# A change to a kernel

A Trainium2 kernel in raw Bass for eight cores. Each change is traced through the code before it is run; then its result is given, and at the end why.

## The inputs

From the reference program:

~~~python
kernel_name = 'mk_conv_preact_d2_conv_nhwc192_r2_f5de6b'
~~~

The reference program's inputs, by name, type and shape, before any split over the cores:

~~~text
x: float32 [16, 32, 32, 96]
L0_conv_Wq: float32 [96, 8, 32]
L0_conv_bq: float32 [8, 32]
L0_conv_Wk: float32 [98, 8, 32]
L0_conv_bk: float32 [8, 32]
L0_conv_Wv: float32 [98, 8, 32]
L0_conv_bv: float32 [8, 32]
L0_conv_Wo: float32 [8, 32, 96]
L0_conv_bo: float32 [96]
L1_conv_A: float32 [96, 96]
L1_conv_Bv: float32 [96]
L1_conv_Cv: float32 [96]
L1_conv_Dv: float32 [96]
L1_conv_res_scale: float32 [1]
~~~

## The kernel

This version passes the check below. Parts that the changes do not touch are left out, as marked.

~~~python
import concourse.bass as bass
from concourse import mybir
from contextlib import ExitStack
def after(eng, semaphore, count):
    if count > 0:
        eng.wait_ge(semaphore, count)
def scan_pieces(chunks, length, groups, ends_first):
    pieces, place, last = [], {}, length - 1
    def piece(name, powers, c0, c1, j, shift, src_j, *needs):
        place[name] = len(pieces)
        pieces.append((powers, c0, c1, j, shift, src_j, max([place[n] + 1 for n in needs], default=0)))
    def inside(c):
        return f"inside{next(n for n, (c0, c1) in enumerate(groups) if c0 <= c < c1)}.{last}"
    def end(c, powers):
        before = inside(0) if c == 1 else f"end{c - 1}"
        piece(f"end{c}", powers, c, c + 1, length - len(powers), 1, last, before, *([inside(c)] if inside(c) in place else []))
    for j in range(1, length):
        for n, (c0, c1) in enumerate(groups):
# ... lines 19 to 31 left out
def pieces_through(pieces, chunk):
    return max(n for n, p in enumerate(pieces) if p[1] <= chunk < p[2]) + 1
def conv_attention_scan(nc, ins, out, shape, heads, depth, groups):
    B, H, W, C = shape
    f32 = mybir.dt.float32
    ALU, ACT, AX = mybir.AluOpType, mybir.ActivationFunctionType, mybir.AxisListType
    P = 128
    N_TOK = H * W
    HP, WP = H + 2, W + 2
    BR, BC = 4, 8
    KR, KC = BR + 2, BC + 2
    NB, NQ, NK, KPAD = W // BC, BR * BC, KR * KC, 64
    STRIPS = H // BR
    SLOTS = B * STRIPS
    HG = heads // 2
    QC = NB * NQ
    CA = C + 3
    NSEQ = H + W + 2
    CHUNK = 4
    CHUNKS = H // CHUNK
    HALF = H // 2
    MEMBERS = C // groups
# ... lines 54 to 63 stand in the diff
    x_v = ins["x"].rearrange("b h w c -> b (h w c)").rearrange("b (p n) -> b p n", p=P)
    y_v = out.rearrange("b h w c -> b (h w c)").rearrange("b (p n) -> b p n", p=P)
    PLACES = ("early", "mid", "late", "end")
    JOBS = {(-1, n): job for n, job in enumerate([("XT", 0, 0), ("XT", 0, 1), ("G1", 0), ("K", 0, 0, 0), ("K", 0, 0, 1)])}
# ... lines 68 to 75 stand in the diff
    def done_at(job):
        return [JOBS[at] for at in ORDER].index(job) + 1
    def drains_to(job):
        return sum(drained_by_act(JOBS[at]) == drained_by_act(job) for at in ORDER[:done_at(job)])
    ctx = ExitStack()
    with ctx:
        def sb(name, dims, dt=f32):
            return ctx.enter_context(nc.sbuf_tensor(name, dims, dt))
        def pb(name, banks=1):
            return ctx.enter_context(nc.psum_tensor(name, [P, 512 * banks], f32))
        def sem(name):
            return ctx.enter_context(nc.semaphore(name))
        fixed_in = sb("fixed_in", [P, P + KPAD])
# ... lines 89 to 95 stand in the diff
        rows_in = sb("rows_in", [2, heads * depth + W + H])
        wv_rows, pos = rows_in[:, 0:heads * depth], rows_in[:, heads * depth:]
        wv_pos = sb("wv_pos", [P, 2, 2])
        drift = sb("drift", [2, C])
        lines = sb("lines", [C, W + H])
        fixed = sb("fixed", [C, N_TOK])
        powers = sb("powers", [C, 6, C])
        made_vecs = sb("made_vecs", [C, 2])
        A1, T1, A2, T2, A3, A4 = range(6)
        POWER = {1: A1, 2: A2, 3: A3, 4: A4}
        vecs = sb("vecs", [C, 5])
        bvec, cvec, dvec, res_vec, bovec = (vecs[:, n:n + 1] for n in range(5))
        drvec, minus_b = made_vecs[:, 0:1], made_vecs[:, 1:2]
        by_token = sb("by_token", [P, 2, NJ * C])
        x_cm = sb("x_cm", [C, N_TOK])
        xp = sb("xp", [CA, 2, HP * WP])
        x_res = sb("x_res", [C, 2, N_TOK])
# ... lines 113 to 122 stand in the diff
        probs = sb("probs", [P, 2, heads, KPAD])
        pt_sb = sb("pt_sb", [P, 2, HG, NB, NQ])
        o_sb = sb("o_sb", [P, 2, heads * depth])
        ot_sb = sb("ot_sb", [P, 2, 2, QC])
        x1 = sb("x1", [C, 2, N_TOK])
        STATS2 = 4
        stats2 = sb("stats2", [C, 2, STATS2, 6])
        gn2 = sb("gn2", [C, 2, 4])
        mean2 = gn2[:, :, 0:1]
        blank = sb("blank", [P, P])
# ... lines 133 to 138 left out
        direct = sb("direct", [C, 2, 2, H])
        weighed_lines = sb("weighed_lines", [C, 2, H])
        own = sb("own", [C, 2, N_TOK])
        weighed = sb("weighed", [C, 2, N_TOK])
        y_cm = sb("y_cm", [C, 2, NJ, P])
        score_ps = pb("score_ps", 2)
        score_banks = [score_ps[:, 0:512], score_ps[:, 512:1024]]
        pt_ps, op_ps, qt_ps, scan_ps, v_ps, job_ps = (pb(n) for n in ("pt_ps", "op_ps", "qt_ps", "scan_ps", "v_ps", "job_ps"))
        SCAN_BANKS = [[scan_ps], [v_ps, score_banks[0], qt_ps, score_banks[1]]]
        OUT_BANKS = [[job_ps, pt_ps], [qt_ps, op_ps]]
        LAST = SLOTS - 1
# ... lines 150 to 153 left out
        def heads_of(g):
            return slice(0, heads) if g is None else slice(HG * g, HG * g + HG)
        def pairs_of(g):
            return range(HG) if g is None else range(HG // 2 * g, HG // 2 * (g + 1))
        def scores_of(g):
            banks = score_ps[:, :].rearrange("p (r h k) -> p r h k", r=2, k=KPAD)[:, :, 0:HG, 0:NK]
# ... lines 160 to 168 left out
            return qt_ps[:, 2 * QC:4 * QC] if g is None else pt_bank(g)
        def proj_bank(s):
            return v_ps[0:C, 0:QC] if s in (LAST - 2, LAST) else op_ps[0:C, 3 * QC:4 * QC]
        NORM_ROWS = [(0, 2 * BR + 1), (2 * BR + 1, H)]
        BANK_OF = {("XT", 0, 1): score_banks[0], ("K", 0, 0, 1): pt_ps, ("K", 0, 1, 1): scan_ps} | {("K", 1, part, 1): scan_ps for part in range(len(K_ROWS[1]))}
        masked, scored, maxed, shifted, exped, recipd = (sem(n) for n in ("masked", "scored", "maxed", "shifted", "exped", "recipd"))
        ones_made = sem("ones_made")
        transposed, pt_ready, pv_done, o_ready = (sem(n) for n in ("transposed", "pt_ready", "pv_done", "o_ready"))
# ... lines 177 to 183 stand in the diff
        stats2_done, averaged2, guarded2, rstd2 = (sem(n) for n in ("stats2_done", "averaged2", "guarded2", "rstd2"))
        members_made = sem("members_made")
        g2_done = sem("g2_done")
        in_dve = [sem("in_dve0"), sem("in_dve1")]
        in_pool = [sem("in_pool0"), sem("in_pool1")]
        in_act = [sem("in_act0"), sem("in_act1")]
        scan_mm = [sem("scan_mm0"), sem("scan_mm1")]
        scan_add = [sem("scan_add0"), sem("scan_add1")]
# ... lines 192 to 209 left out
        pos_in = [sem("pos_in0"), sem("pos_in1")]
        values_zeroed, pads_zeroed, borders_zeroed = (sem(n) for n in ("values_zeroed", "pads_zeroed", "borders_zeroed"))
        blank_zeroed = sem("blank_zeroed")
        DRIFT_IN, SCAN_IN = 80, 32
        drift_done, drift_made, lines_made, fixed_made = (sem(n) for n in ("drift_done", "drift_made", "lines_made", "fixed_made"))
        dr_made = sem("dr_made")
        xp_img = [xp[:, i, :].rearrange("p (h w) -> p h w", w=WP) for i in range(2)]
        def key_part(i, part, keys):
            r0, n = K_ROWS[i][part]
            return keys.rearrange("p (r w) -> p r w", w=WP)[:, r0:r0 + n, :]
# ... lines 220 to 233 stand in the diff
            return act_drained if drained_by_act(job) else dve_drained
        def by_head(scores):
            return scores.rearrange("p (h k) -> p h k", k=KPAD)
        def pair_at(j):
            return 2 * (j % 2) + j // 2
        def columns(i, t0, t1):
            return state[:, i].rearrange("c a j n -> c (a j) n")[:, t0:t1, 0:W]
        def rows(i, t0, t1):
            return state[:, i].rearrange("c a j n -> c (a j) n")[:, t0:t1, W:W + H]
        def diagonal(i, k):
            return state[:, i].rearrange("c a j n -> c (a j) n")[:, :, W + H + k]
        POOL_CHUNKS = [[(0, 4), (4, 8)], [(0, 2), (2, 4), (4, 6)]]
        DVE_CHUNKS = (6, 8)
        POOL_ROWS = H // 2
        ALONG_CHUNKS = [[(0, 4), (4, 8)], [(0, 2), (2, 4), (4, 6), (6, 7), (7, 8)]]
        def diagonals(i):
            return state[:, i].rearrange("c a j n -> c n (a j)")[:, W + H:W + H + 2]
        LINES = [slice(0, (W + 1) * (H - 1) + 1, W + 1), slice(W - 1, (W - 1) * H + 1, W - 1)]
        SCAN_GROUPS = [(0, 3), (3, 6), (6, 8)]
        PIECES = [scan_pieces(CHUNKS, CHUNK, [(0, 4), (4, 8)], False), scan_pieces(CHUNKS, CHUNK, SCAN_GROUPS, True)]
        SCAN_FROM = SLOTS - 4
        SCAN_AT = [(SCAN_FROM, 3)] + [(s, k) for s in (SLOTS - 3, SLOTS - 2) for k in range(4)]
        TAIL_PIECES = range(len(SCAN_AT), len(PIECES[0]))
        NORM2_SLOT = STRIPS + 2
# ... lines 258 to 263 left out
        ROUNDS = [[(T1, None, A1)], [(A2, T1, A1), (T2, A1, T1)], [(A3, T1, A2), (A4, T2, A2)]]
        POWER_SLOT = 3
        block = ctx.enter_context(nc.Block())
        def chunk_rows(c0, c1):
            return slice(W * CHUNK * c0, W * CHUNK * c1)
# ... lines 269 to 272 left out
        def by_rows(ap):
            return ap.rearrange("c (h q j) -> c h q j", q=W // NJ, j=NJ)
        def y_half(i, u):
            n = NJ // 2
            return y_cm[:, i].rearrange("c j (h q) -> c h q j", q=W // NJ)[:, :, :, n * u:n * u + n]
# ... lines 278 to 281 left out
        def _(sp):
            sp.dma_start(ident, ins["constants"][:, 0:P]).then_inc(norm_in, 16)
            half = slice(NJ // 2 * C, NJ * C)
            sp.dma_start(by_token[:, 0, half], x_v[0][:, half]).then_inc(x_halves[1], 16)
            sp.dma_start(weights[:, :, :].rearrange("c k n -> c (k n)"), ins["weights"]).then_inc(weights_in, 16)
            sp.dma_start(xp[C:CA, 0, :], ins["pos_k"]).then_inc(pos_in[0], 16)
            for r in range(2):
                sp.dma_start(wv_rows[:, P * r:P * r + P].rearrange("c (g n) -> c g n", g=2), ins["rows"][:, 0:heads * depth].rearrange("c (g r n) -> c r g n", g=2, r=2)[:, r])\
                    .then_inc(drift_in, 16)
            sp.dma_start(pos, ins["rows"][:, heads * depth:]).then_inc(drift_in, 16)
            for hg in range(2):
                sp.dma_start(wo[2 * depth * hg:2 * depth * (hg + 1)], ins["wo"].rearrange("(r n) (g c) -> n g r c", r=2, g=2)[:, hg]).then_inc(drift_in, 16)
            sp.dma_start(fixed_in[:, P:], ins["constants"][:, P:]).then_inc(mask_in, 16)
            sp.dma_start(vecs[:, :], ins["vectors"]).then_inc(scan_in, 16)
# ... lines 296 to 313 stand in the diff
                    sp.wait_ge(out_copied[i], u + 1)
                    half = slice(NJ // 2 * C * u, NJ // 2 * C * (u + 1))
                    sp.dma_start(y_v[i][:, half], by_token[:, i, half]).then_inc(stored, 16)
            sp.wait_ge(stored, 16 * 4)
        @block.tensor
        def _(pe):
            def scores(s):
                i, n = divmod(s, STRIPS)
                pe.wait_ge(q_ready, s + 1)
                after(pe, masked, s)
                needed = next(p for p, (r0, rows_) in enumerate(K_ROWS[i]) if BR * n + KR <= r0 + rows_)
                for hg in range(2):
                    pe.wait_ge(drained(("K", i, needed, hg)), drains_to(("K", i, needed, hg)))
                    for r in range(2):
                        part = slice(2 * depth * r, 2 * depth * (r + 1))
                        for b in range(NB):
# ... lines 330 to 337 stand in the diff
                after(pe, ot_ready, s - 3)
                pe.wait_ge(xp_ready, 2 * i + (1 if n < 2 else 2))
                src = xp_img[i][:, 1 + BR * n:1 + BR * n + BR, 1:W + 1].rearrange("p r (b c) -> p b r c", c=BC)
                for hg in range(2):
# ... lines 342 to 357 stand in the diff
                after(pe, pt_ready, s)
                if g == 1:
                    pe.wait_ge(drained(JOBS[ORDER[-1]]), drains_to(JOBS[ORDER[-1]]))
                for j in pairs_of(g):
                    src = probs[:, s % 2, 2 * j:2 * j + 2, :].rearrange("p h k -> p (h k)")
                    done = nc.tensor.transpose(pt_bank(g)[:, P * j:P * j + P], src, ident)
                done.then_inc(transposed, 1)
            def weighted(s, g=None):
                pe.wait_ge(v_loaded[s % VALUE_BUFS], loads_of(s))
                pe.wait_ge(pt_ready, count(s, g))
                if g is None:
                    after(pe, o_ready, s)
                    after(pe, x1_ready, s - 1)
                else:
                    pe.wait_ge(masked, count(s, g))
                for j in pairs_of(g):
                    for b in range(NB):
                        done = nc.tensor.matmul(o_bank(g)[NQ * b:NQ * b + NQ, 2 * DS * j:2 * DS * (j + 1)],
                                                pt_sb[:, s % 2, j, b, :], v_sb[:, s % VALUE_BUFS, b, :, pair_at(j), :], start=True, stop=True)
                done.then_inc(pv_done, 1)
            def turn(s, g=None):
                pe.wait_ge(o_ready, count(s, g))
                if g is None:
                    after(pe, ot_ready, s)
                    pe.wait_ge(q_ready, min(s + 4, SLOTS))
                for half in range(2) if g is None else [g]:
                    done = nc.tensor.transpose(ot_bank(g)[:, QC * half:QC * half + QC], o_sb[:, s % 2, P * half:P * half + P], ident)
                done.then_inc(turned, 1)
            def project(s):
                after(pe, x1_ready, s if s != LAST else LAST - 1)
                if s < LAST - 2:
                    pe.wait_ge(o_ready, s + 2)
                if s == LAST - 2:
                    pe.wait_ge(v_ready, len(V_SLOTS))
                if s == LAST - 1:
                    pe.wait_ge(o_ready, LAST)
                for half in range(2):
                    if half in halves(s) or half == 0:
                        pe.wait_ge(ot_ready, s + 1 + half)
                    done = nc.tensor.matmul(proj_bank(s), wo[:, half, :], ot_sb[:, s % 2, half, :],
                                            start=(half == 0), stop=(half == 1))
                done.then_inc(projected, 1)
            def group_statistics(bank, stats):
                stats = stats[:, :, :].rearrange("c k n -> c (k n)")
                n = stats.shape[1]
                for m in range(MEMBERS):
                    done = nc.tensor.matmul(bank[0:C, n * m:n * m + n], members[:, m, :], stats, start=True, stop=True)
                return done
            def run_job(job):
                bank = BANK_OF.get(job, job_ps)
                if job[0] == "XT":
                    i, u = job[1:]
                    for j in range(NJ // 2):
                        jj = u * (NJ // 2) + j
                        done = nc.tensor.transpose(bank[0:C, P * j:P * j + P], by_token[:, i, C * jj:C * jj + C], ident)
                elif job[0] == "K":
                    _, i, part, hg = job
                    done = nc.tensor.matmul(key_bank(i, part, bank), wk[:, P * hg:P * hg + P], key_part(i, part, xp[:, i, :]), start=True, stop=True)
                else:
                    done = group_statistics(bank, stats1 if job[0] == "G1" else stats2[:, job[1]])
                done.then_inc(job_done, 1)
            def job_slot(s, where):
# ... lines 420 to 433 left out
                elif job[0] == "G2":
                    pe.wait_ge(stats2_done, STATS2 * (i + 1))
                elif job[0] == "K":
                    pe.wait_ge(xp_ready, 2 * i + 2)
                run_job(job)
            def power_round(r):
# ... lines 440 to 443 left out
                for n, (_, left, right) in enumerate(ROUNDS[r]):
                    dst = scan_ps[0:C, C * n:C * n + C]
                    if left is None:
                        done = nc.tensor.transpose(dst, powers[:, right, :], ident[0:C, 0:C])
                    else:
                        done = nc.tensor.matmul(dst, powers[:, left, :], powers[:, right, :], start=True, stop=True)
                done.then_inc(power_done, 1)
            def scan_product(i, p):
# ... lines 452 to 462 left out
                after(pe, scan_add[i], max(needs, p - nb + 1))
                for j, power in enumerate(terms):
                    done = nc.tensor.matmul(scan_bank(i, p)[:, :, j, :], powers[:, POWER[power], :], state[:, i, c0 - shift:c1 - shift, src_j, :],
                                            start=True, stop=True)
                done.then_inc(scan_mm[i], 1)
            def out_transposes(i, u):
                pe.wait_ge(y_ready[i], u + 1)
                after(pe, y_pool, i * u)
                for j in range(NJ // 2):
                    done = nc.tensor.transpose(OUT_BANKS[i][u][:, C * j:C * j + C], y_cm[:, i, u * (NJ // 2) + j, :], ident[0:C, 0:C])
                done.then_inc(out_done[i], 1)
            def keep_busy(n, bank):
                for _ in range(n):
                    nc.tensor.matmul(bank[:, 0:P], blank[:, :], blank[:, :], start=True, stop=True)
# ... lines 477 to 489 left out
            for g in range(2):
                done = nc.tensor.transpose((op_ps, qt_ps)[g][:, 0:2], wv_rows[:, P * g:P * g + P], ident[0:2, 0:2])
            done.then_inc(drift_done, 1)
            keep_busy(2, pt_ps)
            pe.wait_ge(drift_made, 1)
            for g in range(2):
                done = nc.tensor.matmul(scan_ps[0:2, 0:C], wv_pos[:, g, :], wo[:, g, :], start=(g == 0), stop=(g == 1))
            done.then_inc(drift_done, 1)
            keep_busy(1, pt_ps)
            pe.wait_ge(weights_in, 16)
            pe.wait_ge(pos_in[0], 16)
            pe.wait_ge(borders_zeroed, 1)
            pe.wait_ge(xp_ready, 1)
# ... lines 503 to 508 stand in the diff
                for k in pieces_at(s, 0):
                    scan_product(0, k)
                scores(s)
                for k in pieces_at(s, 1):
                    scan_product(0, k)
                for m in pairs_at(s)[:-1]:
                    values(m)
# ... lines 516 to 521 left out
                if s + 1 < SLOTS:
# ... lines 523 to 526 left out
                job_slot(s, "early")
                job_slot(s, "mid")
# ... lines 529 to 562 left out
            keep_busy(3, job_ps)
            for p in range(len(PIECES[1])):
                scan_product(1, p)
            for u in range(2):
                out_transposes(0, u)
            keep_busy(12, scan_ps)
            for u in range(2):
# ... lines 570 to 583 stand in the diff
                nc.scalar.activation(pr, pr, ACT.Exp, scale=SCALE).then_inc(exped, 1)
            def q_copy(s):
                after(act, scored, s - 1)
# ... lines 587 to 600 stand in the diff
                act.wait_ge(transposed, count(s, g))
                j0, j1 = pairs_of(g)[0], pairs_of(g)[-1] + 1
                nc.scalar.activation(pt_sb[:, s % 2, j0:j1].rearrange("p j b q -> p (j b q)"), pt_bank(g)[:, P * j0:P * j1], ACT.Copy)\
                    .then_inc(pt_ready, 1)
            def ot_copy(s, g=None):
                after(act, projected, s - 1)
                act.wait_ge(turned, count(s, g))
                h0, h1 = (0, 2) if g is None else (g, g + 1)
                nc.scalar.activation(ot_sb[:, s % 2, h0:h1].rearrange("p g q -> p (g q)"), ot_bank(g)[:, QC * h0:QC * h1], ACT.Copy).then_inc(ot_ready, 1)
            def drain_job(job):
                bank = BANK_OF.get(job, job_ps)
                act.wait_ge(job_done, done_at(job))
                if job[0] == "XT":
                    u = job[2]
                    dst = x_cm[:, :].rearrange("c (p j) -> c p j", j=NJ)[:, :, u * (NJ // 2):(u + 1) * (NJ // 2)]
                    src = bank[0:C, :].rearrange("c (j p) -> c p j", p=P)
                    nc.scalar.activation(dst, src, ACT.Copy).then_inc(act_drained, 1)
                else:
                    _, i, part, hg = job
                    for e in range(2):
                        done = nc.scalar.activation(key_part(i, part, k_bd[:, i, hg, e, :]), key_bank(i, part, bank), ACT.Copy, scale=parity[:, e:e + 1])
                    done.then_inc(act_drained, 1)
            def job_slot(s, where):
                job = JOBS.get((s, where), ("none",))
                if job[0] not in ("XT", "K") or not drained_by_act(job):
                    return
                if job == ("XT", 1, 0):
                    act.wait_ge(xp_ready, 2)
                    act.wait_ge(res_ready, 1)
                drain_job(job)
            def scan_inputs(i, t0, t1):
                act.wait_ge(scale2, i + 1)
                tokens = x1[:, i, :].rearrange("c (h w) -> c h w", w=W)
                nc.scalar.activation(rows(i, t0, t1).rearrange("c w h -> c h w"), tokens[:, :, t0:t1], ACT.Identity, bias=b_bv[:, i, :], scale=s_bv[:, i, :])\
# ... lines 635 to 638 left out
            def weigh_down(i, c0, c1):
                act.wait_ge(scan_add[i], pieces_through(PIECES[i], c1 - 1))
                after(act, down_pool[0], i * len(POOL_CHUNKS[0]))
                dst = weighed[:, 0, chunk_rows(c0, c1)].rearrange("c (h w) -> c h w", w=W)
                nc.scalar.activation(dst, down(i, c0, c1), ACT.Copy, scale=cvec).then_inc(down_weighed[i], 1)
            def weigh_along(i, c0, c1):
                act.wait_ge(scan_add[i], len(PIECES[i]) if c1 == CHUNKS else pieces_through(PIECES[i], c1 - 1))
                after(act, y_ready[0], 2 * i)
                dst = weighed[:, 1, :].rearrange("c (h w) -> c w h", w=W)[:, CHUNK * c0:CHUNK * c1, :]
                nc.scalar.activation(dst, rows(i, CHUNK * c0, CHUNK * c1), ACT.Copy, scale=cvec).then_inc(along_weighed[i], 1)
            def out_copy(i, u):
                act.wait_ge(out_done[i], u + 1)
                n = NJ // 2 * C
                nc.scalar.activation(by_token[:, i, u * n:u * n + n], OUT_BANKS[i][u][:, 0:n], ACT.Copy).then_inc(out_copied[i], 1)
            half = slice(0, NJ // 2 * C)
# ... lines 654 to 658 left out
            act.wait_ge(drift_done, 1)
            for g in range(2):
                done = nc.scalar.activation(wv_pos[:, g, :], (op_ps, qt_ps)[g][:, 0:2], ACT.Copy)
            done.then_inc(drift_made, 1)
            act.wait_ge(drift_done, 2)
            nc.scalar.activation(drift[:, :], scan_ps[0:2, 0:C], ACT.Copy, scale=-1.0).then_inc(drift_made, 1)
            act.wait_ge(pos_in[0], 16)
            act.wait_ge(borders_zeroed, 1)
# ... lines 667 to 682 stand in the diff
                    scan_inputs(0, 0, HALF)
                    scan_inputs(0, HALF, H)
                for m in pairs_at(s)[:-1]:
                    v_copy(m)
                if s + 1 < SLOTS:
                    q_copy(s + 1)
                job_slot(s, "early")
                job_slot(s, "mid")
# ... lines 691 to 710 left out
            nc.scalar.activation(weighed_lines[:, :, :], diagonals(0), ACT.Copy, scale=cvec).then_inc(line_terms[0], 1)
# ... lines 712 to 716 left out
            for n, chunks in enumerate(POOL_CHUNKS[1]):
# ... lines 718 to 726 left out
        def _(dve):
            def add_mask(s, g=None):
                after(dve, transposed, s - 1)
                dve.wait_ge(scored, s + 1)
                nc.vector.tensor_tensor(by_bank(probs[:, s % 2, heads_of(g), 0:NK], g), scores_of(g), by_bank(mask[:, heads_of(g)], g), ALU.add)\
                    .then_inc(masked, 1)
            def maxima(s, g=None):
                dve.wait_ge(masked, count(s, g))
                after(dve, shifted, s - 1)
                nc.vector.tensor_reduce(mx[:, s % 2, heads_of(g)], probs[:, s % 2, heads_of(g), 0:NK], AX.X, ALU.max).then_inc(maxed, 1)
            def normalize_heads(s, g=None):
                order = "p (h d) -> p h d"
                by_heads = o_bank(g)[:, 0:heads * DS].rearrange(order, d=DS)[:, heads_of(g)]
                dve.wait_ge(pv_done, count(s, g))
                nc.vector.reciprocal(rsum[:, s % 2, heads_of(g)].unsqueeze(2), by_heads[:, :, depth:DS]).then_inc(recipd, 1)
                after(dve, turned, s - 1)
                dve.wait_ge(recipd, count(s, g))
                o_heads = by_heads[:, :, 0:depth]
                nc.vector.tensor_tensor(o_sb[:, s % 2, :].rearrange(order, d=depth)[:, heads_of(g)], o_heads,
                                        rsum[:, s % 2, heads_of(g)].unsqueeze(2).broadcast_to(list(o_heads.shape)), ALU.mult).then_inc(o_ready, 1)
            def add_residual(s):
                i, n = divmod(s, STRIPS)
# ... lines 749 to 751 left out
                part = slice(BR * W * n, BR * W * (n + 1))
                order = "c (r b k) -> c b r k"
                nc.vector.tensor_tensor(x1[:, i, part].rearrange(order, b=NB, k=BC),
                                        proj_bank(s).rearrange("c (b r k) -> c b r k", b=NB, k=BC),
                                        x_res[:, i, part].rearrange(order, b=NB, k=BC), ALU.add).then_inc(x1_ready, 1)
            def moments2(i, k):
                n = N_TOK // STATS2
                dve.wait_ge(x1_ready, STRIPS * i + (k + 1) * STRIPS // STATS2)
                nc.vector.bn_stats(stats2[:, i, k, :], x1[:, i, n * k:n * k + n]).then_inc(stats2_done, 1)
            def group_moments(gn, bank, parts, averaged, made):
                nc.vector.bn_aggr(gn[:, 0:2], bank[0:C, 0:MEMBERS * parts * 6]).then_inc(averaged[0], 1)
                dve.wait_ge(*averaged)
                nc.vector.tensor_scalar(gn[:, 2:3], gn[:, 1:2], EPS, None, ALU.add).then_inc(made, 1)
            def normalize(i, part):
                r0, r1 = NORM_ROWS[part]
                dve.wait_ge(rstd1, i + 1)
                nc.vector.tensor_scalar(xp_img[i][0:C, 1 + r0:1 + r1, 1:W + 1], x_cm[:, W * r0:W * r1].rearrange("c (h w) -> c h w", w=W),
                                        gn1[:, 0:1], gn1[:, 3:4], ALU.subtract, ALU.mult).then_inc(xp_ready, 1)
            def drain_keys(job):
                _, i, part, hg = job
                bank = BANK_OF.get(job, job_ps)
                dve.wait_ge(job_done, done_at(job))
                r0, n = K_ROWS[i][part]
                dst = k_bd[:, i, hg, :, WP * r0:WP * (r0 + n)]
                nc.vector.tensor_tensor(dst, bank[:, 0:WP * n].unsqueeze(1).broadcast_to([P, 2, WP * n]),
                                        parity[:, :].unsqueeze(2).broadcast_to([P, 2, WP * n]), ALU.mult).then_inc(dve_drained, 1)
            def job_slot(s, where):
                job = JOBS.get((s, where), ("none",))
                if job[0] == "K" and not drained_by_act(job):
                    drain_keys(job)
                elif job[0] in ("G1", "G2"):
                    dve.wait_ge(job_done, done_at(job))
                    gn, parts, made = (gn1, 2, guarded1) if job[0] == "G1" else (gn2[:, job[1], :], STATS2, guarded2)
                    group_moments(gn, job_ps, parts, (dve_drained, drains_to(job)), made)
# ... lines 786 to 792 left out
            def scan_inputs(i, t0, t1):
                dve.wait_ge(scale2, i + 1)
                tokens = x1[:, i, :].rearrange("c (h w) -> c h w", w=W)
                nc.vector.tensor_scalar(columns(i, t0, t1), tokens[:, t0:t1], mean2[:, i, :], s_bv[:, i, :], ALU.subtract, ALU.mult)\
                    .then_inc(in_dve[i], 1)
            def scan_sum(i, p):
                dve.wait_ge(scan_mm[i], p + 1)
                terms, c0, c1, j = PIECES[i][p][:4]
                dst = state[:, i, c0:c1, j:j + len(terms), :]
                nc.vector.tensor_tensor(dst, dst, scan_bank(i, p), ALU.add).then_inc(scan_add[i], 1)
# ... lines 803 to 810 left out
            def add_lines():
# ... lines 812 to 814 left out
                for k, line in enumerate(LINES):
                    nc.vector.tensor_tensor(own[:, 1, line], own[:, 1, line], direct[:, 1, k, :], ALU.add).then_inc(lines_added[1], 1)
            def add_down(i, c0, c1):
                dve.wait_ge(scan_add[i], pieces_through(PIECES[i], c1 - 1))
                dve.wait_ge(own_ready[i], 1)
                part = own[:, i, chunk_rows(c0, c1)].rearrange("c (h w) -> c h w", w=W)
                nc.vector.scalar_tensor_tensor(part, down(i, c0, c1), cvec, part, ALU.mult, ALU.add).then_inc(down_dve, 1)
            def finish(u):
                dve.wait_ge(lines_added[1], 2)
                dve.wait_ge(along_weighed[1], len(ALONG_CHUNKS[1]) - 1 + u)
                part = slice(0, H if u == 0 else POOL_ROWS)
                nc.vector.tensor_tensor(y_half(1, u)[:, part], half_of(weighed[:, 1, :], u)[:, part], half_of(own[:, 1, :], u)[:, part], ALU.add)\
                    .then_inc(y_ready[1], 1)
            def power_copy(r):
                dve.wait_ge(power_done, r + 1)
                first, n = ROUNDS[r][0][0], len(ROUNDS[r])
                assert [x[0] for x in ROUNDS[r]] == list(range(first, first + n))
                nc.vector.tensor_copy(powers[:, first:first + n, :].rearrange("c k n -> c (k n)"), scan_ps[0:C, 0:C * n]).then_inc(power_made, 1)
            nc.vector.memset(blank[:, :], 0.0).then_inc(blank_zeroed, 1)
            dve.wait_ge(norm_in, 16)
            nc.vector.tensor_reduce(parity[:, :], ident.rearrange("p (a e d) -> p e a d", e=2, d=depth), AX.XY, ALU.add).then_inc(parity_made, 1)
            of_group = ident[0:C, 0:C].rearrange("p (g m) -> p m g", m=MEMBERS).unsqueeze(3)
            nc.vector.tensor_copy(members[:, :, :].rearrange("p m (g k) -> p m g k", k=MEMBERS),
                                  of_group.broadcast_to([C, MEMBERS, groups, MEMBERS])).then_inc(members_made, 1)
            for u, bank in enumerate((job_ps, score_banks[0])):
                dve.wait_ge(job_done, u + 1)
                nc.vector.bn_stats(stats1[:, u, :], bank[0:C, :]).then_inc(stats1_done, 1)
            dve.wait_ge(act_drained, drains_to(("XT", 0, 1)))
            dve.wait_ge(job_done, done_at(("G1", 0)))
            group_moments(gn1, job_ps, 2, (dve_drained, drains_to(("G1", 0))), guarded1)
            dve.wait_ge(borders_zeroed, 1)
            normalize(0, 0)
            normalize(0, 1)
# ... lines 848 to 853 stand in the diff
                if s in (4, 5):
                    u = s - 4
                    dve.wait_ge(act_drained, drains_to(("XT", 1, u)))
                    nc.vector.bn_stats(stats1[:, u, :], x_cm[:, :].rearrange("c (p j) -> c p j", j=NJ)[:, :, NJ // 2 * u:NJ // 2 * (u + 1)])\
                        .then_inc(stats1_done, 1)
                if s == 6:
                    dve.wait_ge(borders_zeroed, 2)
# ... lines 861 to 870 left out
                if s == SCAN_FROM:
                    scan_inputs(0, 0, HALF)
                    scan_inputs(0, HALF, H)
# ... lines 874 to 882 left out
                job_slot(s, "early")
                job_slot(s, "mid")
# ... lines 885 to 911 left out
            for n, (c0, c1) in enumerate(SCAN_GROUPS):
# ... lines 913 to 928 left out
        def _(pool):
            def shift(s, g=None):
                pool.wait_ge(maxed, count(s, g))
                scores = probs[:, s % 2, heads_of(g), 0:NK]
                nc.gpsimd.tensor_tensor(scores, scores, mx[:, s % 2, heads_of(g)].unsqueeze(2).broadcast_to(list(scores.shape)), ALU.subtract)\
# ... lines 934 to 936 left out
            def add_down(i, n):
                part = chunk_rows(*POOL_CHUNKS[i][n])
                pool.wait_ge(own_ready[i], 1)
                pool.wait_ge(down_weighed[i], n + 1)
                nc.gpsimd.tensor_tensor(own[:, i, part], own[:, i, part], weighed[:, 0, part], ALU.add).then_inc(down_pool[i], 1)
            def scan_inputs(i):
                pool.wait_ge(scale2, i + 1)
                for k, line in enumerate(LINES[:2 - i]):
                    nc.gpsimd.tensor_scalar(diagonal(i, k), x1[:, i, line], mean2[:, i, :], s_bv[:, i, :], ALU.subtract, ALU.mult)\
                        .then_inc(in_pool[i], 1)
            def own_lines(i):
                pool.wait_ge(scale2, i + 1)
                for k, line in enumerate(LINES):
                    nc.gpsimd.tensor_scalar(direct[:, i, k, :], x1[:, i, line], mean2[:, i, :], s_dr[:, i, :], ALU.subtract, ALU.mult)\
                        .then_inc(line_terms[i], 1)
            def add_lines(source):
                for k, line in enumerate(LINES):
# ... lines 954 to 959 left out
                if i == 1:
                    pool.wait_ge(act_drained, drains_to(("XT", 1, 1)))
                nc.gpsimd.tensor_tensor(x_res[:, i, :], x_cm[:, :], fixed[:, :], ALU.add).then_inc(res_ready, 1)
            nc.gpsimd.memset(minus_half[:, :], -0.5).then_inc(pads_zeroed, 1)
            nc.gpsimd.memset(probs[:, :, :, :], 0.0).then_inc(pads_zeroed, 1)
            nc.gpsimd.memset(xp[0:C, 0, :], 0.0).then_inc(borders_zeroed, 1)
            pool.wait_ge(pads_zeroed, PADS)
# ... lines 967 to 972 stand in the diff
            pool.wait_ge(lines_made, 1)
            of_columns, of_rows = lines[:, 0:W].unsqueeze(1), lines[:, W:W + H].unsqueeze(2)
            nc.gpsimd.tensor_tensor(fixed[:, :].rearrange("c (h w) -> c h w", w=W), of_columns.broadcast_to([C, H, W]),
                                    of_rows.broadcast_to([C, H, W]), ALU.add).then_inc(fixed_made, 1)
            pool.wait_ge(fixed_made, 1)
            for s in range(1, SLOTS):
                for g in halves(s):
# ... lines 980 to 1013 left out
            part = slice(POOL_ROWS, H)
            nc.gpsimd.tensor_tensor(y_half(1, 1)[:, part], half_of(weighed[:, 1, :], 1)[:, part], half_of(own[:, 1, :], 1)[:, part], ALU.add)\
                .then_inc(y_pool, 1)
CORES, GROUPS = 8, 32
def shape_constants(h, w):
# ... lines 1019 to 1023 left out
    mask = _np.full((br * bc, pad), -1e30)
    mask[:, :kr * kc] = _np.where(near.reshape(br * bc, kr * kc), 0, -1e30)
# ... lines 1026 to 1029 left out
    constants = _np.concatenate([_np.eye(128), _np.tile(mask, (w // bc, 1))], axis=1)
    f = lambda v: _np.ascontiguousarray(v, dtype=_np.float32)
    return {"pos_k": f(pos_k.reshape(3, -1)), "pos_q": f(pos_q), "constants": f(constants)}
def kernel(**inputs):
# ... lines 1034 to 1039 left out
    b, h, w, c = given["x"].shape
    heads, depth = given["L0_conv_bq"].shape
    hd = heads * depth
# ... lines 1043 to 1046 left out
    wv, wo = given["L0_conv_Wv"].reshape(-1, hd), given["L0_conv_Wo"].reshape(2, hd // 2, c)
    vectors = [given["L1_conv_Bv"], given["L1_conv_Cv"], given["L1_conv_Dv"], _np.repeat(given["L1_conv_res_scale"], c), given["L0_conv_bo"]]
    shared = {
        "constants": constants["constants"], "pos_k": constants["pos_k"],
        "weights": _np.concatenate([rows_of("k", 0), rows_of("q", 2), rows_of("v", 0)], axis=1),
        "rows": _np.concatenate([wv[c:c + 2], constants["pos_q"]], axis=1),
# ... lines 1053 to 1058 left out
    args = {n.removeprefix("in_"): nc.dram_tensor(n, a.shape, _mybir.dt.from_np(a.dtype), kind="ExternalInput").ap() for n, a in shards[0].items()}
    out = nc.dram_tensor("out_0", (per, h, w, c), _mybir.dt.float32, kind="ExternalOutput").ap()
    conv_attention_scan(nc, args, out, (per, h, w, c), heads, depth, GROUPS)
    r = _run(nc, shards, core_ids=list(range(CORES)))
    return _np.concatenate([r.results[core]["out_0"] for core in range(CORES)], axis=0)
~~~

## The check

Each version is built for the chip and then run in the instruction-level simulator with its race detector on. The run must end, and the outputs must be finite and agree with the reference within bounds. A version can fail by a data race, a semaphore race, a deadlock, NaN or inf, wrong values, a read of memory that it has not written, or a refusal by the build. The simulator fills memory that was never written with NaN and refuses most reads of bytes that still belong to an earlier tile.

## Change 1, to the kernel above

~~~diff
--- before.py
+++ after.py
@@ -54,10 +54,9 @@
     NJ = N_TOK // P
     K_ROWS = [[(0, 6), (6, 8), (14, 10), (24, 10)], [(0, 10), (10, 12), (22, 12)]]
     VALUE_BUFS = 3
-    V_ROWS, V_PAIRS = [(0, 12), (12, 24), (24, HP)], NB // 2
-    V_KEYS = KC * max(r1 - r0 for r0, r1 in V_ROWS)
-    WIN_SLOTS = [-1, 0, 3, 7, 8, 10]
-    V_SLOTS = [0, 1, 1, 2, 4, 5, 7, 8, 9, 10, 11, 12]
+    V_PAIRS = STRIPS // 2
+    V_SLOTS = [0, 1, 2, 5, 8, 9, 10, 12]
+    V_STORES = 4
     EPS, SCALE = 1e-5, float(depth) ** -0.5
     PADS = 2
     assert B == 2 and STRIPS == 8 and H == W
@@ -68,8 +67,8 @@
     JOBS |= {(0, "early"): ("K", 0, 1, 0), (0, "mid"): ("K", 0, 1, 1), (1, "mid"): ("K", 0, 2, 0), (2, "early"): ("K", 0, 2, 1),
              (2, "end"): ("XT", 1, 0), (3, "early"): ("XT", 1, 1), (3, "late"): ("K", 0, 3, 0), (4, "early"): ("K", 0, 3, 1),
              (5, "mid"): ("G1", 1), (7, "early"): ("K", 1, 0, 0), (7, "mid"): ("K", 1, 0, 1),
-             (8, "early"): ("K", 1, 1, 0), (8, "mid"): ("K", 1, 1, 1), (10, "early"): ("K", 1, 2, 0), (10, "mid"): ("K", 1, 2, 1),
-             (11, "early"): ("G2", 0)}
+             (8, "early"): ("K", 1, 1, 0), (9, "early"): ("K", 1, 1, 1), (10, "early"): ("K", 1, 2, 0),
+             (11, "early"): ("G2", 0), (11, "mid"): ("K", 1, 2, 1)}
     ORDER = sorted(JOBS, key=lambda at: (at[0], PLACES.index(at[1]) if at[0] >= 0 else at[1]))
     def drained_by_act(job):
         return job[0] == "XT" or (job[0] == "K" and job[3] == 0)
@@ -89,7 +88,8 @@
         ident = fixed_in[:, 0:P]
         members = sb("members", [C, MEMBERS, C])
         parity = sb("parity", [P, 2])
-        mask = fixed_in[:, P:P + NK].unsqueeze(1).broadcast_to([P, heads, NK])
+        by_column = sb("by_column", [P, NK])
+        mask = by_column[:, :].unsqueeze(1).broadcast_to([P, heads, NK])
         weights = sb("weights", [CA, 3, heads * depth])
         wk, wq, wv = (weights[:, n, :] for n in range(3))
         wo = sb("wo", [P, 2, C])
@@ -113,10 +113,11 @@
         k_bd = sb("k_bd", [P, 2, 2, 2, HP * WP])
         stats1 = sb("stats1", [C, 2, 6])
         gn1 = sb("gn1", [C, 4])
-        xw = sb("xw", [CA, 2, NB, V_KEYS])
         q_sb = sb("q_sb", [P, 2, 2, QC])
         DS = depth + 1
-        v_tok = sb("v_tok", [P, 2, NB, 2, HG, DS])
+        v_tok = sb("v_tok", [P, 2, 2, 2, HG, DS])
+        v_edge = sb("v_edge", [2 * W + HP, 2, 2, HG, DS])
+        v_windows = nc.dram_tensor("v_windows", (B, STRIPS, WP, KR, 2 * HG * DS), f32, kind="Internal").ap()
         v_sb = sb("v_sb", [P, VALUE_BUFS, NB, 2, HG, DS])
         mx = sb("mx", [P, 2, heads])
         rsum = sb("rsum", [P, 2, heads])
@@ -177,7 +178,10 @@
         turned, ot_ready = sem("turned"), sem("ot_ready")
         projected, x1_ready, q_done, q_ready = (sem(n) for n in ("projected", "x1_ready", "q_done", "q_ready"))
         v_done, v_ready = sem("v_done"), sem("v_ready")
-        win_ready = sem("win_ready")
+        mask_made = sem("mask_made")
+        edge_done, edge_ready = sem("edge_done"), sem("edge_ready")
+        v_stored = [sem("v_stored0"), sem("v_stored1")]
+        edges_stored = [sem("edges_stored0"), sem("edges_stored1")]
         v_loaded = [sem(f"v_loaded{n}") for n in range(VALUE_BUFS)]
         xp_ready, res_ready, scale2 = (sem(n) for n in ("xp_ready", "res_ready", "scale2"))
         stats1_done, guarded1, rstd1 = (sem(n) for n in ("stats1_done", "guarded1", "rstd1"))
@@ -220,14 +224,10 @@
         def key_bank(i, part, bank):
             n = K_ROWS[i][part][1]
             return bank[:, 0:n * WP].rearrange("p (r w) -> p r w", w=WP)
-        def value_parts(s):
-            i, n = divmod(s, STRIPS)
-            parts = [(len(V_ROWS) * i + g, max(r0, BR * n), min(r1, BR * n + KR)) for g, (r0, r1) in enumerate(V_ROWS)]
-            return [p for p in parts if p[1] < p[2]]
+        def stored_pairs(i, n):
+            return range(V_PAIRS * i + max(n - 1, 0) // 2, V_PAIRS * i + min(n + 1, STRIPS - 1) // 2 + 1)
         def loads_of(s):
-            return 16 * sum(2 * len(value_parts(n)) for n in range(s % VALUE_BUFS, s + 1, VALUE_BUFS))
-        def groups_at(slot):
-            return [g for g in range(len(WIN_SLOTS)) if WIN_SLOTS[g] == slot]
+            return 16 * 2 * (s // VALUE_BUFS + 1)
         def pairs_at(slot):
             return [m for m in range(len(V_SLOTS)) if V_SLOTS[m] == slot]
         def drained(job):
@@ -296,18 +296,44 @@
             sp.dma_start(powers[:, A1, :], ins["A"]).then_inc(scan_in, 16)
             sp.dma_start(by_token[:, 1, :], x_v[1]).then_inc(x_loaded, 16)
             sp.dma_start(xp[C:CA, 1, :], ins["pos_k"]).then_inc(pos_in[1], 16)
+            def store_values(m):
+                i, t = m // V_PAIRS, 2 * (m % V_PAIRS)
+                sp.wait_ge(v_ready, m + 1)
+                tokens = v_tok[:, m % 2].rearrange("k t e j d -> k t (e j d)")
+                for n in range(2):
+                    sp.dma_start(v_windows[i, t + n, 1:1 + W, 1:1 + BR, :].rearrange("c r n -> r c n"), tokens[:, n]).then_inc(v_stored[m % 2], 16)
+                above, below = slice(max(t - 1, 0), t + 1), slice(t + 1, min(t + 3, STRIPS))
+                sp.dma_start(v_windows[i, above, 1:1 + W, KR - 1, :].rearrange("n c x -> c n x"), tokens[0:W, above.start + 1 - t:2]).then_inc(v_stored[m % 2], 16)
+                sp.dma_start(v_windows[i, below, 1:1 + W, 0, :].rearrange("n c x -> c n x"), tokens[P - W:P, 0:below.stop - t - 1]).then_inc(v_stored[m % 2], 16)
+            def store_edges(i):
+                sp.wait_ge(edge_ready, 2)
+                edge = v_edge[:, :].rearrange("k t e j d -> k t (e j d)")
+                sp.dma_start(v_windows[i, 0, 1:1 + W, 0, :], edge[0:W, 0]).then_inc(edges_stored[i], 16)
+                sp.dma_start(v_windows[i, STRIPS - 1, 1:1 + W, KR - 1, :], edge[W:2 * W, 0]).then_inc(edges_stored[i], 16)
+                for column, k0, side in ((0, 2 * W, 0), (WP - 1, 0, 1)):
+                    sp.dma_start(v_windows[i, :, column, 1:1 + BR, :], edge[k0 + 1:k0 + 1 + H, side]).then_inc(edges_stored[i], 16)
+                    sp.dma_start(v_windows[i, :, column, 0, :], edge[k0:k0 + H:BR, side]).then_inc(edges_stored[i], 16)
+                    sp.dma_start(v_windows[i, :, column, KR - 1, :], edge[k0 + BR + 1:k0 + HP:BR, side]).then_inc(edges_stored[i], 16)
             def load_values(s):
+                i, n = divmod(s, STRIPS)
                 after(sp, pv_done, s - VALUE_BUFS + 1)
-                for g, r0, r1 in value_parts(s):
-                    sp.wait_ge(v_ready, V_PAIRS * (g + 1))
-                    n, first = divmod(s, STRIPS)[1], V_ROWS[g % len(V_ROWS)][0]
-                    dst, src = KC * (r0 - BR * n), KC * (r0 - first)
-                    for e in range(2):
-                        sp.dma_start(v_sb[KPAD * e + dst:KPAD * e + dst + KC * (r1 - r0), s % VALUE_BUFS, :, e].rearrange("k b j d -> k b (j d)"),
-                                     v_tok[src:src + KC * (r1 - r0), g % 2, :, e].rearrange("k b j d -> k b (j d)")).then_inc(v_loaded[s % VALUE_BUFS], 16)
+                sp.wait_ge(edges_stored[i], 16 * 8)
+                for m in stored_pairs(i, n):
+                    sp.wait_ge(v_stored[m % 2], 16 * V_STORES * (m // 2 + 1))
+                first = v_windows[i, n, 0:1, 0:1, 0:1]
+                for e in range(2):
+                    keys = bass.AP(tensor=first.tensor, offset=first.offset + HG * DS * e, ap=[[2 * HG * DS, NK], [BC * KR * 2 * HG * DS, NB], [1, HG * DS]])
+                    sp.dma_start(v_sb[KPAD * e:KPAD * e + NK, s % VALUE_BUFS, :, e].rearrange("k b j d -> k b (j d)"), keys).then_inc(v_loaded[s % VALUE_BUFS], 16)
+            sp.wait_ge(ones_made, 2)
+            store_edges(0)
+            store_values(0)
             sp.wait_ge(values_zeroed, 1)
-            sp.wait_ge(ones_made, 1)
             for s in range(SLOTS):
+                if s == 2:
+                    store_edges(1)
+                for m in range(1, len(V_SLOTS)):
+                    if s == min(n for n in range(SLOTS) if m in stored_pairs(*divmod(n, STRIPS))):
+                        store_values(m)
                 load_values(s)
             for i in range(2):
                 for u in range(2):
@@ -330,8 +356,8 @@
                             keys = k_bd[part, i, hg].rearrange("p h (r w) -> p h r w", w=WP)
                             keys = keys[:, :, BR * n:BR * n + KR, BC * b:BC * b + KC]
                             dst = score_banks[r][NQ * b:NQ * b + NQ, 2 * KPAD * hg:2 * KPAD * (hg + 1)]
-                            dst = by_head(dst)[:, :, 0:NK].rearrange("p h (r w) -> p h r w", w=KC)
-                            done = nc.tensor.matmul(dst, q_sb[part, s % 2, hg, NQ * b:NQ * b + NQ], keys, start=True, stop=True)
+                            dst = by_head(dst)[:, :, 0:NK].rearrange("p h (w r) -> p h w r", r=KR)
+                            done = nc.tensor.matmul(dst, q_sb[part, s % 2, hg, NQ * b:NQ * b + NQ], keys.rearrange("p h r w -> p h w r"), start=True, stop=True)
                 done.then_inc(scored, 1)
             def queries(s):
                 i, n = divmod(s, STRIPS)
@@ -342,16 +368,23 @@
                     dst = qt_ps[:, QC * hg:QC * hg + QC].rearrange("p (b r c) -> p b r c", b=NB, c=BC)
                     done = nc.tensor.matmul(dst, wq[:, P * hg:P * hg + P], src, start=True, stop=True)
                 done.then_inc(q_done, 1)
+            def values_of(tokens, k0, t):
+                k1 = k0 + tokens.shape[1]
+                dst = v_ps[k0:k1, heads * depth * t:heads * depth * (t + 1)].rearrange("k (e j d) -> k e j d", e=2, d=depth)
+                return nc.tensor.matmul(dst, tokens, wv.rearrange("c (j e d) -> c e j d", e=2, d=depth), start=True, stop=True)
+            def edge_values():
+                values_of(xp_img[0][:, 0, 1:1 + W], 0, 0)
+                values_of(xp_img[0][:, HP - 1, 1:1 + W], W, 0)
+                values_of(xp_img[0][:, :, 0], 2 * W, 0)
+                values_of(xp_img[0][:, :, WP - 1], 0, 1).then_inc(edge_done, 1)
             def values(m):
-                g, pair = divmod(m, V_PAIRS)
-                i, part = divmod(g, len(V_ROWS))
-                r0, r1 = V_ROWS[part]
+                i, t = m // V_PAIRS, 2 * (m % V_PAIRS)
                 after(pe, v_ready, m)
-                pe.wait_ge(win_ready, g + 1)
-                for t in range(2):
-                    dst = v_ps[0:KC * (r1 - r0), heads * depth * t:heads * depth * (t + 1)].rearrange("k (e j d) -> k e j d", e=2, d=depth)
-                    done = nc.tensor.matmul(dst, xw[:, g % 2, 2 * pair + t, 0:KC * (r1 - r0)], wv.rearrange("c (j e d) -> c e j d", e=2, d=depth),
-                                            start=True, stop=True)
+                pe.wait_ge(edge_ready, 2)
+                pe.wait_ge(xp_ready, 2 * i + (1 if t == 0 else 2))
+                for n in range(2):
+                    for r in range(BR):
+                        done = values_of(xp_img[i][:, 1 + BR * (t + n) + r, 1:1 + W], W * r, n)
                 done.then_inc(v_done, 1)
             def transposes(s, g=None):
                 pe.wait_ge(exped, count(s, g))
@@ -503,6 +536,7 @@
             run_job(("K", 0, 0, 0))
             queries(0)
             run_job(("K", 0, 0, 1))
+            edge_values()
             pe.wait_ge(drift_made, 2)
             nc.tensor.matmul(op_ps[0:C, 0:W + H], drift[:, :], pos[:, :], start=True, stop=True).then_inc(drift_done, 1)
             for s in range(SLOTS):
@@ -570,14 +604,11 @@
                 out_transposes(1, u)
         @block.scalar
         def _(act):
-            def windows(g):
-                i, part = divmod(g, len(V_ROWS))
-                r0, r1 = V_ROWS[part]
-                act.wait_ge(xp_ready, 2 * i + 2)
-                after(act, v_done, V_PAIRS * (g - 1))
-                first = xp_img[i][:, r0:r1, 0:KC]
-                src = bass.AP(tensor=first.tensor, offset=first.offset, ap=[first.ap[0], [BC, NB], [WP, r1 - r0], [1, KC]])
-                nc.scalar.activation(xw[:, g % 2, :, 0:KC * (r1 - r0)].rearrange("p b (r w) -> p b r w", w=KC), src, ACT.Copy).then_inc(win_ready, 1)
+            def edge_copy():
+                act.wait_ge(edge_done, 1)
+                for t, n in enumerate((2 * W + HP, HP)):
+                    nc.scalar.activation(v_edge[0:n, t].rearrange("k e j d -> k (e j) d")[:, :, 0:depth],
+                                         v_ps[0:n, heads * depth * t:heads * depth * (t + 1)].rearrange("k (h d) -> k h d", d=depth), ACT.Copy).then_inc(edge_ready, 1)
             def exps(s, g=None):
                 act.wait_ge(shifted, count(s, g))
                 pr = probs[:, s % 2, heads_of(g), 0:NK]
@@ -587,14 +618,9 @@
                 act.wait_ge(q_done, s + 1)
                 nc.scalar.activation(q_sb[:, s % 2].rearrange("p g q -> p (g q)"), qt_ps[:, 0:2 * QC], ACT.Copy).then_inc(q_ready, 1)
             def v_copy(m):
-                g, pair = divmod(m, V_PAIRS)
-                n = KC * (V_ROWS[g % len(V_ROWS)][1] - V_ROWS[g % len(V_ROWS)][0])
-                readers = [s for s in range(SLOTS) if g - 2 in [part[0] for part in value_parts(s)]]
-                for s in readers[-VALUE_BUFS:]:
-                    act.wait_ge(v_loaded[s % VALUE_BUFS], loads_of(s))
+                after(act, v_stored[m % 2], 16 * V_STORES * (m // 2))
                 act.wait_ge(v_done, m + 1)
-                nc.scalar.activation(v_tok[0:n, g % 2, 2 * pair:2 * pair + 2].rearrange("k b e j d -> k (b e j) d")[:, :, 0:depth],
-                                     v_ps[0:n, :].rearrange("k (h d) -> k h d", d=depth), ACT.Copy)\
+                nc.scalar.activation(v_tok[:, m % 2].rearrange("k t e j d -> k (t e j) d")[:, :, 0:depth], v_ps[:, :].rearrange("k (h d) -> k h d", d=depth), ACT.Copy)\
                     .then_inc(v_ready, 1)
             def pt_copy(s, g=None):
                 after(act, pv_done, s - 1)
@@ -667,16 +693,12 @@
             act.wait_ge(parity_made, 1)
             drain_job(("K", 0, 0, 0))
             q_copy(0)
-            windows(0)
-            act.wait_ge(pos_in[1], 16)
-            act.wait_ge(borders_zeroed, 2)
+            edge_copy()
             act.wait_ge(scan_in, SCAN_IN)
             act.wait_ge(drift_done, 3)
             nc.scalar.activation(lines[:, 0:W], op_ps[0:C, 0:W], ACT.Identity, bias=bovec)
             nc.scalar.activation(lines[:, W:W + H], op_ps[0:C, W:W + H], ACT.Copy).then_inc(lines_made, 1)
             for s in range(SLOTS):
-                for g in groups_at(s):
-                    windows(g)
                 if s >= 3:
                     ot_copy(s - 3)
                 if s == SCAN_FROM:
@@ -848,6 +870,8 @@
             dve.wait_ge(parity_made, 1)
             drain_keys(("K", 0, 0, 1))
             dve.wait_ge(mask_in, 16)
+            nc.vector.tensor_copy(by_column[:, :].rearrange("p (w r) -> p w r", r=KR), fixed_in[:, P:P + NK].rearrange("p (r w) -> p w r", w=KC)).then_inc(mask_made, 1)
+            dve.wait_ge(mask_made, 1)
             for s in range(SLOTS):
                 for p in pieces_at(s, 0):
                     scan_sum(0, p)
@@ -967,6 +991,7 @@
             pool.wait_ge(guarded1, 1)
             inverse_root(gn1, rstd1)
             nc.gpsimd.memset(xp[0:C, 1, :], 0.0).then_inc(borders_zeroed, 1)
+            nc.gpsimd.memset(v_edge[:, :, :, :, depth:DS], 1.0).then_inc(ones_made, 1)
             nc.gpsimd.memset(v_tok[:, :, :, :, :, depth:DS], 1.0).then_inc(ones_made, 1)
             nc.gpsimd.memset(v_sb[:, :, :, :, :, :], 0.0).then_inc(values_zeroed, 1)
             shift(0)
~~~

### Trace

1. Hunks in order.
- Constants: V_ROWS, V_KEYS and WIN_SLOTS go. V_PAIRS = 4, V_SLOTS has 8 entries, V_STORES = 4.
- JOBS: K(1,1,1) moves to (9, early), K(1,2,1) to (11, mid).
- mask is now read from a new tile, by_column.
- xw goes, v_tok shrinks, and v_edge and the DRAM tensor v_windows are new.
- Semaphores: win_ready goes; mask_made, edge_done, edge_ready, v_stored[2] and edges_stored[2] come.
- value_parts becomes stored_pairs, and loads_of changes.
- sp: store_values, store_edges, and a new load_values.
- pe: key order becomes (w r); values_of, edge_values and values now work straight from xp.
- act: windows goes, with the waits on pos_in[1] and borders_zeroed 2. edge_copy comes; v_copy waits on v_stored.
- dve: copy into by_column. pool: memset of v_edge ones.

2. Sizes. H = W = 32, heads = 8, depth = 32, HG = 4, DS = 33, NB = 4, KR = 6, KC = 10, NK = 60, WP = HP = 34. xw (2·4·120·4 = 3840 B) goes, v_tok falls from 8448 to 4224 B, v_edge adds 2112 and by_column 240. SBUF shrinks. Semaphores grow by six.

3. Edge matmuls. Outputs in v_ps: partitions 0:32 and 32:64, then 64:98 at columns 0:256, then 0:34 at columns 256:512. Does the last start=True spoil the first? The Trainium skill's PSUM page says first_mm clears bits and not data, and nothing accumulates here. Start partitions are 0, 32, 64 and 0, and 34 columns from 64 end at 98. The inputs are borders of image 0: `pe.wait_ge(pos_in[0], 16)` and `pe.wait_ge(borders_zeroed, 1)` come before. normalize(0,1) may still run, but it writes rows 10..32, columns 1..32; the edges read rows 0 and 33 and columns 0 and 33. Disjoint.

4. edge_copy. n = 98 for t=0 and 34 for t=1, each incrementing edge_ready, total 2. values(0) waits `edge_ready, 2` before reusing v_ps. act reaches edge_copy after q_copy(0), whose queries precede edge_values on pe. No cycle.

5. values(m). m=0: image rows 0..7, xp_ready 1; NORM_ROWS[0] covers rows 0..8. m=3: t=6, rows 24..31, xp_ready 2. m=7: xp_ready 4. Outputs sit at W*r = 0, 32, 64, 96, columns 256n; 4·32 partitions fill v_ps, so v_copy over all 128 partitions reads only written data. `after(pe, v_ready, m)` protects the bank. project(13) waits v_ready 8, which is len(V_SLOTS).

6. store_values. Two strip DMAs plus above and below give four, as V_STORES says. m=0: above = strip 0 from token index 1, below = strips 1,2 from indices 0,1. m=1 (t=2): above = strips 1,2, below = 3,4. m=3 (t=6): above = 5,6, below = strip 7 from index 0. Row 5 of window n is the first row of strip n+1; row 0 is the last row of strip n-1. Both agree. The strip stores pair a [4,32,264] destination with a [128,264] source: 33792 elements on both sides, in the same order. Whether the builder wants equal dims is not shown.

7. store_edges. Two rows, then three DMAs for each of two columns: 8, as the wait `16 * 8` expects. Left column k0=64: 65:97 gives 32 rows, 64:96:4 gives 8 tops, 69:98:4 gives 8 bottoms. The right column is the same from k0=0 at side 1. Every element of each window is written. Ones: pool increments ones_made twice, sp waits 2.

8. load_values. stored_pairs: n=0 {0}, n=1 and 2 {0,1}, n=3 and 4 {1,2}, n=5 and 6 {2,3}, n=7 {3}. Pair m touches strips t-1..t+2, so these are exactly the writers of window n. Address: key stride 264, block stride 8·6·264, e offset 132; last column 24+9 = 33. In bounds. Two DMAs give 32 per use, as loads_of says. Semaphore mixing: the store of m+2 needs v_copy(m+2), which waits `16 * V_STORES * (m // 2)` on the same semaphore, so increments of m are complete first. The DMA page requires the full count, and every wait uses it.

9. Is there a deadlock? Stores go out at sp iterations 0,1,3,5,8,9,11,13; copies come in slots 0,1,2,5,8,9,10,12. v_copy(6) in slot 10 needs store 4 at iteration 8, behind load(7), which needs pv_done 5. v_copy(7) in slot 12 needs store 5 at iteration 9, behind load(8) with pv_done 6. Since act does ot_copy(s-3) in slot s, weighted work is far enough along. load(13) needs v_ready 8, made in slot 12. No cycle.

10. Key order. Scores write `p h w r` and keys are permuted alike, [2,10,6] on both sides. by_column is written as (w r) from (r w), with `dve.wait_ge(mask_made, 1)` before add_mask on the same engine. v_sb rows are also c·6+r. Pad rows 60..63 stay zero by values_zeroed. Values, mask and scores agree.

11. Jobs. Slot 10 scores need rows to 14, part 1, drained by slot 9. Slot 13 needs part 2, drained by slot 11; slot 12 needs rows to 22, still part 1. K(1,2,1) uses scan_ps in slot 11. The first scan product comes at (12, 3); in_dve increments come from dve after its slot 11 drain, though the product's own waits are left out. ORDER[-1] becomes K(1,2,1), again dve drained, and drained/drains_to follow.

12. Removed waits. act no longer reads xp, so its own need is gone. `dve.wait_ge(borders_zeroed, 2)` at s == 6 keeps the zero fill ordered before normalize(1, .). Does anything still order the pos_in[1] DMA before pe reads xp[C:CA, 1]? Printed pe lines wait only xp_ready 3 or 4. Before the change act's wait reached pe through act_drained, dve and xp_ready. The lines after dve's s == 6 wait, and parts of pe's slot and job code, are left out and may hold this wait. No printed line settles it, so it stays open.

13. Weighing. No certain fault is found. The riskiest new access is the DRAM round trip through v_windows, closed by `sp.wait_ge(v_stored[m % 2], 16 * V_STORES * (m // 2 + 1))` with `edges_stored[i], 16 * 8`. The open points are the pos_in[1] order (a data race if missing) and, less likely, the unequal DMA dims. The forecast is that the version passes.

Verdict before the run: it passes the check (chance of passing: 77 in 100).

### Result

The version failed with a semaphore race.

~~~text
SemaphoreRace: The program ends on core 0 but no engine of the core is ordered after these semaphore increments. Wait for each on core 0 before the program ends (a plain Pool drain also waits for Pool's own DMAs):
  semaphore $188 pos_in1: SP (I-65) (incremented it to 16)
~~~

## Trying a fix

Step 12 left this open. `pos_in1` is `pos_in[1]`, raised to 16 by SP's load of `xp[C:CA, 1, :]`; its only wait went with `windows(0)`. The tensor engine reads those rows, so the wait is put there, before its slot loop.

~~~diff
--- before.py
+++ after.py
@@ -540,4 +540,5 @@
             pe.wait_ge(drift_made, 2)
             nc.tensor.matmul(op_ps[0:C, 0:W + H], drift[:, :], pos[:, :], start=True, stop=True).then_inc(drift_done, 1)
+            pe.wait_ge(pos_in[1], 16)
             for s in range(SLOTS):
                 for k in pieces_at(s, 0):
~~~

The wait counts the full 16 and stands before every read of image 1 on the tensor engine, the only reader of those rows. SP issues the load before `sp.wait_ge(ones_made, 2)`, so no cycle arises. No count or space total changes. The remaining risk is a second fault in the omitted lines or in wrong values, which a message given at the program's end could have hidden; it looks small. Chance of passing: 91 in 100.

The patched version passed the check.

The run confirms that the patched version passes the check; it was not run on a chip. The wait cures the fault. It stands ahead of PE's image 0 slots too, as the deleted wait stood ahead of Activation's. Restoring `act.wait_ge(pos_in[1], 16)` before Activation's slot loop is another place. The message bears out "its only wait": with that wait deleted, no engine was ordered after the increment. "the only reader of those rows" holds for the printed lines; some lines are left out, so it partly rests on a guess.

## Why change 1 failed

The message gives the rule: some engine must be ordered after each such increment before the program ends. The final `sp.wait_ge(stored, 16 * 4)` counts other DMAs. The deleted wait stood before Activation's slot loop and reached PE through `act_drained`, DVE and `xp_ready`. By the Trainium skill's DMA page, only the full count means that all of a DMA's data has landed, and after change 1 no engine waits for that of `pos_in[1]`.

The trace in hindsight. Step 12 reached the place and asked the right question about `pos_in[1]`, but left it open and counted it only as a possible data race; step 13 then forecast a pass. The diff removes the wait and adds no replacement, which step 12 saw but answered with the possibility of a wait in the lines left out. The increment also needs a waiter by the end of the program, whichever engine reads the rows, which the trace did not consider. The retained printed waits in this family are on `pos_in[0]`; with lines left out this pointed to an orphaned semaphore without proving it. Step 12 was right that act's "own need is gone" and that the deleted wait had carried the ordering to PE.

Step 5 is also short: it checked `xp_ready` for `values` of image 1, which covers the normalized channels, and not the position rows that the same matmul contracts over. Step 2's figures for `xw` and `v_tok` hold.

To carry over. When a change deletes a block that reads a DMA-filled buffer, list each wait deleted with it and find, for each semaphore, another wait that orders the remaining readers and the end of the program after the DMA.
